# LayerNorm, then parallel 16-head attention and ternary-weight gated FFN, plus residual

A Trainium2 kernel in Tile, and a series of changes to it. Each change is traced through the code, then its result is given.

The kernel normalises 2048 rows of `x`, transposes them into `xnT`, rounds the three FFN weights to -1, 0 or 1, and adds the FFN output to the residual tiles `ys`. Attention then runs over 64 blocks, each one head and 512 queries, in four steps of 128 queries. At step `u`, `scores(u + LEAD)` makes logits on TensorE, their maximum on VectorE and the exponentials on ScalarE; the exponentials go through DRAM tiles `row` into `part`, `transposed` writes them to `pTs`, and `weighted` and `projected` form the output and add it to `ys`. The loop stands in `tc.manual_schedule()`, so each engine takes its work in code order. Tile supplies the semaphores and gives each tile one of its tag's slots, which is freed after the tile's last access.

## The reference

~~~python
import numpy as np
import jax
import jax.numpy as jnp
def _softmax(x, axis=-1):
    return jax.nn.softmax(x, axis=axis)
def _gelu(x):
    return jax.nn.gelu(x, approximate=True)
def _silu(x):
    return jax.nn.silu(x)
def _sigmoid(x):
    return jax.nn.sigmoid(x)
def _layernorm(x, axis=-1, eps=1e-05):
    m = jnp.mean(x, axis=axis, keepdims=True)
    v = jnp.var(x, axis=axis, keepdims=True)
    return (x - m) / jnp.sqrt(v + eps)
def _scatter_add(tgt, idx, src, axis=0):
    return tgt.at[idx].add(src)
def _segment_sum(src, seg, n):
    return jax.ops.segment_sum(src, seg, n)
kernel_name = 'mk_prb_d1_jaxref_r8_60bc6a'
def setup_inputs(seed: int=0):
    np.random.seed(seed)
    _w = jnp.asarray
    def _L0_attn_setup():
        import jax, jax.numpy as jnp
        import numpy as np
        H = 16
        D = 128
        key = jax.random.key(seed)
        k1, k2, k3 = jax.random.split(key, 3)
        B, S, dim = (2, 256, 256)
        x = jax.random.normal(k1, (B, S, dim), dtype=jnp.float32)
        Wqkv = jax.random.normal(k2, ((H + 2 * H) * D, dim), dtype=jnp.float32) * 0.02
        Wout = jax.random.normal(k3, (dim, H * D), dtype=jnp.float32) * 0.02
        return {'x': x, 'Wqkv': Wqkv, 'Wout': Wout}
    _L0_attn_in = _L0_attn_setup()
    def _L0_ffn_setup():
        import jax, jax.numpy as jnp
        import numpy as np
        EPS = 1e-08
        def _quantize(w):
            gamma = jnp.mean(jnp.abs(w))
            return jnp.clip(jnp.round(w / (gamma + EPS)), -1.0, 1.0)
        def _bitlinear(x, w):
            return jnp.matmul(x, _quantize(w).T)
        key = jax.random.key(seed)
        k1, k2, k3, k4 = jax.random.split(key, 4)
        d, h = (256, 704)
        x = jax.random.normal(k1, (4, 256, d), dtype=jnp.float32)
        w1 = jax.random.normal(k2, (h, d), dtype=jnp.float32)
        w2 = jax.random.normal(k3, (h, d), dtype=jnp.float32)
        w3 = jax.random.normal(k4, (d, h), dtype=jnp.float32)
        return {'x': x, 'w1': w1, 'w2': w2, 'w3': w3}
    _L0_ffn_in = _L0_ffn_setup()
    _d = {'L0_attn_x': _L0_attn_in['x'], 'L0_attn_Wqkv': _L0_attn_in['Wqkv'], 'L0_attn_Wout': _L0_attn_in['Wout'], 'L0_ffn_w1': _L0_ffn_in['w1'], 'L0_ffn_w2': _L0_ffn_in['w2'], 'L0_ffn_w3': _L0_ffn_in['w3']}
    _x0 = _d['L0_attn_x']
    _d['L0_attn_x'] = jax.random.normal(jax.random.fold_in(jax.random.key(seed), 1), (1, 2048, 256), dtype=_x0.dtype)
    del _x0
    return _d
def reference(L0_attn_x, L0_attn_Wqkv, L0_attn_Wout, L0_ffn_w1, L0_ffn_w2, L0_ffn_w3):
    def _L0_attn_ref(x, Wqkv, Wout):
        import jax, jax.numpy as jnp
        import numpy as np
        H = 16
        D = 128
        B, S, _ = x.shape
        qkv = jnp.einsum('bsd,ed->bse', x, Wqkv)
        qkv = qkv.reshape(B, S, 3 * H, D)
        q = qkv[:, :, :H]
        k = qkv[:, :, H:2 * H]
        v = qkv[:, :, 2 * H:]
        logits = jnp.einsum('bqhd,bkhd->bhqk', q, k) * D ** (-0.5)
        w = jax.nn.softmax(logits.astype(jnp.float32), axis=-1).astype(logits.dtype)
        out = jnp.einsum('bhqk,bkhd->bqhd', w, v).reshape(B, S, H * D)
        return jnp.einsum('bse,de->bsd', out, Wout)
    def _L0_ffn_ref(x, w1, w2, w3):
        import jax, jax.numpy as jnp
        import numpy as np
        EPS = 1e-08
        def _quantize(w):
            gamma = jnp.mean(jnp.abs(w))
            return jnp.clip(jnp.round(w / (gamma + EPS)), -1.0, 1.0)
        def _bitlinear(x, w):
            return jnp.matmul(x, _quantize(w).T)
        x1 = _bitlinear(x, w1)
        x2 = _bitlinear(x, w2)
        hidden = jax.nn.sigmoid(x1) * x2
        return _bitlinear(hidden, w3)
    x = L0_attn_x
    xn = _layernorm(x, axis=-1)
    x = x + _L0_attn_ref(xn, L0_attn_Wqkv, L0_attn_Wout) + _L0_ffn_ref(xn, L0_ffn_w1, L0_ffn_w2, L0_ffn_w3)
    return x
_drawn_inputs = setup_inputs
def setup_inputs(seed=0):
    import zlib
    import numpy as np
    out = dict(_drawn_inputs(seed))
    spreads = {}
    factors = {'L0_attn_Wqkv': 8.0, 'L0_attn_Wout': 8.0}
    for name, (base, spread) in spreads.items():
        noise = np.random.default_rng([zlib.crc32(name.encode()), seed]).standard_normal(out[name].shape)
        drawn = base * np.exp(spread * noise) if base else spread * noise
        out[name] = jnp.asarray(drawn.astype(out[name].dtype))
    for name, factor in factors.items():
        out[name] = (out[name] * factor).astype(out[name].dtype)
    return out
~~~

## The kernel

This version passes the check below.

~~~python
from contextlib import ExitStack
import concourse.bass as bass
import concourse.tile as tile
from concourse import mybir
from concourse.masks import make_identity
from concourse._compat import with_exitstack
F32 = mybir.dt.float32
AF = mybir.ActivationFunctionType
ALU = mybir.AluOpType
AX = mybir.AxisListType
LN_EPS = 1e-05
Q_EPS = 1e-08
@with_exitstack
def layernorm_attention_bitffn_kernel(
    ctx: ExitStack,
    tc: tile.TileContext,
    x: bass.AP,
    wqkvT: bass.AP,
    woutT: bass.AP,
    w1T: bass.AP,
    w2T: bass.AP,
    w3T: bass.AP,
    out: bass.AP,
):
    nc = tc.nc
    P = 128
    S, DM = x.shape
    FF = w1T.shape[1]
    D = P
    HD = woutT.shape[0]
    H = HD // D
    KC = DM // P
    QB = 512
    NB = S // QB
    TB = QB // P
    NKT = S // P
    KQ = NKT // TB
    HALF = S // 2
    FC = -(-FF // P)
    G = 2
    SCALE = D ** -0.5
    LEAD = TB + 2
    const = ctx.enter_context(tc.tile_pool(name="const", bufs=1))
    wpool = ctx.enter_context(tc.tile_pool(name="wpool", bufs=1))
    kvpool = ctx.enter_context(tc.tile_pool(name="kvpool", bufs=2))
    small = ctx.enter_context(tc.tile_pool(name="small", bufs=4))
    ps_s = ctx.enter_context(tc.tile_pool(name="ps_s", bufs=3, space=bass.MemoryType.PSUM))
    ps_av = ctx.enter_context(tc.tile_pool(name="ps_av", bufs=1, space=bass.MemoryType.PSUM))
    ps_m = ctx.enter_context(tc.tile_pool(name="ps_m", bufs=1, space=bass.MemoryType.PSUM))
    ident = const.tile([P, P], F32, tag="ident", name="ident")
    make_identity(nc, ident)
    ys = [const.tile([P, TB, DM], F32, tag=f"y{c}", name=f"y{c}") for c in range(NB)]
    xnT = const.tile([P, KC, S], F32, tag="xnT", name="xnT")
    for c in range(NB):
        nc.sync.dma_start(
            ys[c], x[c * QB : (c + 1) * QB, :].rearrange("(t p) d -> p t d", p=P)
        )
    weights = {}
    def load_weights(g: int, what: str):
        if what == "o":
            w = wpool.tile([P, G, DM], F32, tag="wo", name=f"wo{g}", bufs=2)
            src = woutT[g * G * D : (g + 1) * G * D, :].rearrange("(h p) e -> p h e", p=P)
        else:
            w = wpool.tile([P, KC, G * D], F32, tag=f"w{what}", name=f"w{what}{g}")
            lo = "qkv".index(what) * HD + g * G * D
            src = wqkvT[:, lo : lo + G * D].rearrange("(c p) e -> p c e", p=P)
        nc.sync.dma_start(w, src)
        weights[g, what] = w
    kTs, qTs, vs = {}, {}, {}
    xnT_k = xnT.rearrange("p d (k j r) -> p d j k r", j=P // 32, r=32)
    def k_piece(h: int, c: int):
        if c == 0:
            kTs[h] = kvpool.tile([P, S], F32, tag="kT", name=f"kT{h}")
        w = weights[h // G, "k"]
        pm = ps_m.tile([P, QB], F32, tag="m", name=f"pk{h}_{c}")
        for d in range(KC):
            nc.tensor.matmul(
                pm, w[:, d, bass.ts(h % G, D)], xnT_k[:, d, c],
                start=(d == 0), stop=(d == KC - 1),
            )
        nc.scalar.copy(kTs[h][:, bass.ts(c, QB)], pm)
    def q_piece(h: int, c: int):
        w = weights[h // G, "q"]
        pm = ps_m.tile([P, QB], F32, tag="m", name=f"pq{h}_{c}")
        for d in range(KC):
            nc.tensor.matmul(
                pm, w[:, d, bass.ts(h % G, D)], xnT[:, d, bass.ts(c, QB)],
                start=(d == 0), stop=(d == KC - 1),
            )
        qT = kvpool.tile([P, QB], F32, tag="qT", name=f"qT{h}_{c}", bufs=NB + 1)
        nc.scalar.activation(qT, pm, AF.Copy, scale=SCALE)
        qTs[h, c] = qT
    NV = NKT // 2
    def v_piece(g: int, i: int):
        w = weights[g, "v"]
        pm = ps_m.tile([P, 2, G * D], F32, tag="m", name=f"pv{g}_{i}")
        for j in range(2):
            for d in range(KC):
                nc.tensor.matmul(
                    pm[:, j, :], xnT[:, d, bass.ts(2 * i + j, P)], w[:, d, :],
                    start=(d == 0), stop=(d == KC - 1),
                )
        v = kvpool.tile([P, 2, G * D], F32, tag="v", name=f"v{g}_{i}", bufs=2 * NV)
        nc.scalar.copy(v, pm)
        vs[g, i] = v
    with tc.tile_pool(name="ffn", bufs=2) as fp, tc.tile_pool(name="ffw", bufs=1) as fw:
        w1s = fw.tile([P, KC, FF], F32, tag="w1", name="w1s")
        w2s = fw.tile([P, KC, FF], F32, tag="w2", name="w2s")
        w3s = fw.tile([P, FC, DM], F32, tag="w3", name="w3s")
        whole = FF // P
        rest = FF - whole * P
        for what in "vkqo":
            load_weights(0, what)
        nc.sync.dma_start(w1s, w1T.rearrange("(c p) f -> p c f", p=P))
        nc.sync.dma_start(w2s, w2T.rearrange("(c p) f -> p c f", p=P))
        if rest:
            nc.gpsimd.memset(w3s[:, whole, :], 0.0)
        nc.sync.dma_start(
            w3s[:, :whole, :], w3T[: whole * P, :].rearrange("(c p) e -> p c e", p=P)
        )
        if rest:
            nc.sync.dma_start(w3s[:rest, whole, :], w3T[whole * P :, :])
        for c in range(NB):
            y = ys[c]
            mv = small.tile([P, TB, 2], F32, tag="mv", name=f"mv{c}")
            for t in range(TB):
                st = small.tile([P, 6], F32, tag="st", name=f"st{c}_{t}")
                nc.vector.bn_stats(st, y[:, t, :])
                nc.vector.bn_aggr(mv[:, t, :], st)
            ve = small.tile([P, TB], F32, tag="ve", name=f"ve{c}")
            nc.vector.tensor_scalar(ve, mv[:, :, 1], LN_EPS, None, ALU.add)
            sd = small.tile([P, TB], F32, tag="sd", name=f"sd{c}")
            nc.scalar.activation(sd, ve, AF.Sqrt)
            r0 = small.tile([P, TB], F32, tag="r0", name=f"r0{c}")
            nc.vector.reciprocal(r0, sd)
            e0 = small.tile([P, TB], F32, tag="e0", name=f"e0{c}")
            nc.vector.tensor_tensor(e0, r0, r0, ALU.mult)
            nc.vector.tensor_tensor(e0, e0, ve, ALU.mult)
            nc.vector.tensor_scalar(e0, e0, -0.5, 1.5, ALU.mult, ALU.add)
            rstd = small.tile([P, TB], F32, tag="rstd", name=f"rstd{c}")
            nc.vector.tensor_tensor(rstd, r0, e0, ALU.mult)
            xn = fp.tile([P, TB, DM], F32, tag="xn", name=f"xn{c}")
            for t in range(TB):
                nc.vector.tensor_scalar(
                    xn[:, t, :], y[:, t, :], mv[:, t, 0:1], rstd[:, t : t + 1],
                    ALU.subtract, ALU.mult,
                )
            for d in range(KC):
                pt = ps_s.tile([P, 2, QB], F32, tag="s", name=f"pxn{c}_{d}")
                for t in range(TB):
                    nc.tensor.transpose(pt[:, 0, bass.ts(t, P)], xn[:, t, bass.ts(d, P)], ident)
                nc.scalar.copy(xnT[:, d, bass.ts(c, QB)], pt[:, 0])
        asum = fw.tile([P, 3], F32, tag="asum", name="asum")
        for i, w in enumerate((w1s, w2s, w3s)):
            nc.vector.tensor_reduce(
                asum[:, i : i + 1], w.rearrange("p c f -> p (c f)"), AX.X, ALU.add,
                apply_absolute_value=True,
            )
        ones = fw.tile([P, P], F32, tag="ones", name="ones")
        nc.gpsimd.memset(ones, 1.0)
        pg = ps_m.tile([P, QB], F32, tag="m", name="pg")
        nc.tensor.matmul(pg[:, :3], ones, asum, start=True, stop=True)
        pos = fw.tile([P, 3], F32, tag="pos", name="pos")
        neg = fw.tile([P, 3], F32, tag="neg", name="neg")
        nc.vector.tensor_scalar(
            pos, pg[:, :3], 0.5 / (FF * DM), 0.5 * Q_EPS, ALU.mult, ALU.add
        )
        nc.vector.tensor_scalar(neg, pos, -1.0, None, ALU.mult)
        for i, w in enumerate((w1s, w2s, w3s)):
            wf = w.rearrange("p c f -> p (c f)")
            low = fp.tile([P, FC * DM], F32, tag="low", name=f"low{i}", bufs=1)
            lo = low[:, : wf.shape[1]]
            nc.vector.tensor_scalar(lo, wf, neg[:, i : i + 1], None, ALU.is_lt)
            nc.vector.scalar_tensor_tensor(
                wf, wf, pos[:, i : i + 1], lo, ALU.is_gt, ALU.subtract
            )
        for c in range(NB):
            k_piece(0, c)
        q_piece(0, 0)
        for c in range(NB):
            hid = fp.tile([P, FC, QB], F32, tag="hid", name=f"hid{c}")
            for f in range(FC):
                m = min(P, FF - f * P)
                ph = ps_s.tile([P, 2, QB], F32, tag="s", name=f"ph{c}_{f}")
                for j, w in enumerate((w1s, w2s)):
                    for d in range(KC):
                        nc.tensor.matmul(
                            ph[:m, j, :], w[:, d, f * P : f * P + m], xnT[:, d, bass.ts(c, QB)],
                            start=(d == 0), stop=(d == KC - 1),
                        )
                sg = fp.tile([P, QB], F32, tag="sg", name=f"sg{c}_{f}")
                nc.scalar.activation(sg[:m], ph[:m, 0, :], AF.Sigmoid)
                nc.vector.tensor_tensor(hid[:m, f, :], sg[:m], ph[:m, 1, :], ALU.mult)
            for u in range(TB // 2):
                po = (ps_m, ps_av)[u % 2].tile(
                    [P, 2, DM], F32, tag=("m", "av")[u % 2], name=f"pf{c}_{u}"
                )
                for j in range(2):
                    t = 2 * u + j
                    for f in range(FC):
                        m = min(P, FF - f * P)
                        nc.tensor.matmul(
                            po[:, j, :], hid[:m, f, bass.ts(t, P)], w3s[:m, f, :],
                            start=(f == 0), stop=(f == FC - 1),
                        )
                nc.vector.tensor_tensor(
                    ys[c][:, 2 * u : 2 * u + 2, :], po, ys[c][:, 2 * u : 2 * u + 2, :], ALU.add
                )
    ppool = ctx.enter_context(tc.tile_pool(name="ppool", bufs=2))
    apool = ctx.enter_context(tc.tile_pool(name="apool", bufs=2))
    bounce = ctx.enter_context(tc.tile_pool(name="bounce", bufs=6, space=bass.MemoryType.DRAM))
    NQ = P // 32
    blocks = [(h, b) for h in range(H) for b in range(NB)]
    sums, rinvs, oTs, parts, pTs, avs = {}, {}, {}, {}, {}, {}
    def scores(v: int):
        n, t = divmod(v, TB)
        h, b = blocks[n]
        halves = []
        mx = small.tile([P, 2], F32, tag="mx", name=f"mx{v}")
        for i in range(2):
            s = ps_s.tile([P, HALF], F32, tag="s", name=f"s{v}_{i}")
            for j in range(HALF // QB):
                nc.tensor.matmul(
                    s[:, bass.ts(j, QB)], qTs[h, b][:, bass.ts(t, P)],
                    kTs[h][:, i * HALF + j * QB : i * HALF + (j + 1) * QB],
                    start=True, stop=True,
                )
            nc.vector.tensor_reduce(mx[:, i : i + 1], s, AX.X, ALU.max)
            halves.append(s)
        nm = small.tile([P, 1], F32, tag="nm", name=f"nm{v}")
        nc.vector.tensor_reduce(nm, mx, AX.X, ALU.max, negate=True)
        if t == 0:
            sums[n] = small.tile([P, TB, 2], F32, tag="sum", name=f"sum{n}")
        part = ppool.tile([P, NQ, S // NQ], F32, tag="part", name=f"part{v}", bufs=3)
        for i, s in enumerate(halves):
            p = ppool.tile([P, HALF], F32, tag="p", name=f"p{v}_{i}", bufs=3)
            nc.scalar.activation(
                p, s, AF.Exp, bias=nm, accum_out=sums[n][:, t, i : i + 1],
            )
            row = bounce.tile([P, HALF], F32, tag="row", name=f"row{v}_{i}")
            nc.scalar.dma_start(row, p)
            for j in range(NQ // 2):
                nc.sync.dma_start(
                    part[bass.ts(i * NQ // 2 + j, 32)],
                    row[:, bass.ts(j, S // NQ)].rearrange("(g r) x -> r g x", r=32),
                )
        parts[v] = part
    def inverses(n: int):
        ri = small.tile([P, TB], F32, tag="ri", name=f"ri{n}")
        nc.vector.tensor_tensor(ri, sums[n][:, :, 0], sums[n][:, :, 1], ALU.add)
        nc.vector.reciprocal(ri, ri)
        rinvs[n] = ri
    def transposed(v: int):
        n, t = divmod(v, TB)
        if t == 0:
            pTs[n] = apool.tile([P, TB, NQ, S // NQ], F32, tag="pT", name=f"pT{n}")
        part = parts.pop(v)
        for g in range(0, NQ, 2):
            nc.vector.transpose(pTs[n][:, t, g : g + 2], part[:, g : g + 2])
    def weighted(n: int, k: int):
        h, b = blocks[n]
        if k == 0:
            avs[n] = ps_av.tile([P, QB], F32, tag="av", name=f"av{n}")
        nc.tensor.matmul(
            avs[n], vs[h // G, k // 2][:, k % 2, bass.ts(h % G, D)],
            pTs[n].rearrange("p t g (k q) -> p (t g) k q", q=32)[:, :, k, :],
            start=(k == 0), stop=(k == NKT - 1),
        )
        if k == NKT - 1:
            oT = apool.tile([P, QB], F32, tag="oT", name=f"oT{n}", bufs=1)
            nc.scalar.copy(oT, avs.pop(n))
            oTs[n] = oT
    def projected(n: int, u: int):
        h, b = blocks[n]
        pm = ps_m.tile([P, 2, DM], F32, tag="m", name=f"po{n}_{u}")
        for j in range(2):
            nc.tensor.matmul(
                pm[:, j, :], oTs[n][:, bass.ts(2 * u + j, P)], weights[h // G, "o"][:, h % G, :],
                start=True, stop=True,
            )
        for j in range(2):
            t = 2 * u + j
            nc.vector.scalar_tensor_tensor(
                ys[b][:, t, :], pm[:, j, :], rinvs[n][:, t : t + 1], ys[b][:, t, :],
                ALU.mult, ALU.add,
            )
        if u == TB // 2 - 1 and h == H - 1:
            nc.sync.dma_start(
                out[b * QB : (b + 1) * QB, :].rearrange("(t p) d -> p t d", p=P), ys[b]
            )
    NBK = len(blocks)
    GB = G * NB
    with tc.manual_schedule():
        for u in range(-LEAD, NBK * TB):
            n, t = divmod(u, TB)
            v = u + LEAD
            if v < NBK * TB:
                scores(v)
                h, b = blocks[v // TB]
            if u < 0:
                if v < NB - 1:
                    q_piece(0, v + 1)
                for i in range(v * NV // (LEAD - 1), min(NV, (v + 1) * NV // (LEAD - 1))):
                    v_piece(0, i)
                if v == LEAD - 1 and H > G:
                    load_weights(1, "v")
            elif t == 0:
                if n // GB + 1 < H // G:
                    v_piece(n // GB + 1, n % GB)
            elif t == 1:
                if n:
                    inverses(n - 1)
                    projected(n - 1, 0)
                if n % GB == GB - 1 and n // GB + 2 < H // G:
                    load_weights(n // GB + 2, "v")
            elif t == 2:
                if n % GB == 1 and n // GB + 1 < H // G:
                    load_weights(n // GB + 1, "o")
            if v < NBK * TB and h + 1 < H:
                if v % TB == 0:
                    k_piece(h + 1, b)
                elif v % TB == 1:
                    q_piece(h + 1, b)
                if h % G == 0 and b == NB - 1 and h // G + 1 < H // G:
                    if v % TB == 2:
                        load_weights(h // G + 1, "k")
                    elif v % TB == 3:
                        load_weights(h // G + 1, "q")
            if u >= 0:
                for k in range(t * KQ, (t + 1) * KQ):
                    weighted(n, k)
            if v > 1 and v - 2 < NBK * TB:
                transposed(v - 2)
            if u >= 0 and t == 1 and n:
                projected(n - 1, 1)
        inverses(NBK - 1)
        for u in range(TB // 2):
            projected(NBK - 1, u)
def kernel(**inputs):
    import numpy as _np
    import concourse.bacc as _bacc
    import concourse.tile as _tile
    from concourse import mybir as _mybir
    from concourse.bass_utils import run_bass_kernel_spmd as _run
    x = _np.asarray(inputs["L0_attn_x"])
    laid = {
        "x": x.reshape(x.shape[1:]),
        "wqkvT": _np.asarray(inputs["L0_attn_Wqkv"]).T,
        "woutT": _np.asarray(inputs["L0_attn_Wout"]).T,
        "w1T": _np.asarray(inputs["L0_ffn_w1"]).T,
        "w2T": _np.asarray(inputs["L0_ffn_w2"]).T,
        "w3T": _np.asarray(inputs["L0_ffn_w3"]).T,
    }
    nc = _bacc.Bacc("TRN2", target_bir_lowering=False, num_devices=1)
    arrays, args = {}, []
    for name, a in laid.items():
        a = _np.ascontiguousarray(a)
        arrays[f"in_{name}_dram"] = a
        args.append(
            nc.dram_tensor(
                f"in_{name}_dram", a.shape, _mybir.dt.from_np(a.dtype), kind="ExternalInput"
            ).ap()
        )
    args.append(
        nc.dram_tensor(
            "out_0_dram", laid["x"].shape, _mybir.dt.from_np(x.dtype), kind="ExternalOutput"
        ).ap()
    )
    with _tile.TileContext(nc) as tc:
        layernorm_attention_bitffn_kernel(tc, *args)
    r = _run(nc, [arrays], core_ids=[0])
    return r.results[0]["out_0_dram"].reshape(x.shape)
~~~

## The check

Each version is built for the chip and then run in the instruction-level simulator with its race detector on. The run must end, and the outputs must be finite and agree with the reference within bounds. A version can fail by a data race (a PSUM bank conflict among them), a semaphore race, a deadlock, NaN or inf, wrong values, a read of memory that it has not written, or a refusal by the build. The simulator fills memory that was never written with NaN and refuses most reads of bytes that still belong to an earlier tile. Tile gives a tile its slot at its first write; tiles of one tag take their slots in the order in which the code first writes them, while other ready work may be reordered; a deadlock over slots is found when the kernel is built.

## Change 1, to the kernel above

~~~diff
--- before.py
+++ after.py
@@ -39,14 +39,14 @@
     FC = -(-FF // P)
     G = 2
     SCALE = D ** -0.5
-    LEAD = TB + 2
+    LEAD = TB + 1
     const = ctx.enter_context(tc.tile_pool(name="const", bufs=1))
-    wpool = ctx.enter_context(tc.tile_pool(name="wpool", bufs=1))
+    wpool = ctx.enter_context(tc.tile_pool(name="wpool", bufs=2))
     kvpool = ctx.enter_context(tc.tile_pool(name="kvpool", bufs=2))
     small = ctx.enter_context(tc.tile_pool(name="small", bufs=4))
-    ps_s = ctx.enter_context(tc.tile_pool(name="ps_s", bufs=3, space=bass.MemoryType.PSUM))
-    ps_av = ctx.enter_context(tc.tile_pool(name="ps_av", bufs=1, space=bass.MemoryType.PSUM))
-    ps_m = ctx.enter_context(tc.tile_pool(name="ps_m", bufs=1, space=bass.MemoryType.PSUM))
+    ps_s = ctx.enter_context(tc.tile_pool(name="ps_s", bufs=2, space=bass.MemoryType.PSUM))
+    ps_av = ctx.enter_context(tc.tile_pool(name="ps_av", bufs=2, space=bass.MemoryType.PSUM))
+    ps_m = ctx.enter_context(tc.tile_pool(name="ps_m", bufs=2, space=bass.MemoryType.PSUM))
     ident = const.tile([P, P], F32, tag="ident", name="ident")
     make_identity(nc, ident)
     ys = [const.tile([P, TB, DM], F32, tag=f"y{c}", name=f"y{c}") for c in range(NB)]
~~~

The change shortens `LEAD` from `TB + 2` to `TB + 1`, doubles the default buffers of `wpool`, and splits PSUM as two buffers each for `ps_s`, `ps_av` and `ps_m`. Two things are to be checked: whether `transposed` has written all `TB` parts of `pTs[n]` before the first `weighted(n, k)` reads them, and whether SBUF holds the larger `wpool` beside `kvpool`, `ppool` and `apool`.

`pTs[n]` has four parts, one per `transposed` call, and `weighted(n, k)` reads all four through `[:, :, k, :]`. Within a step `weighted` stands before `transposed(v - 2)`, which with `LEAD` = 5 is `transposed(u + 3)`. At `u` = 4n, `weighted(n, 0)` to `weighted(n, 3)` precede `transposed(4n + 3)` and read a part not yet written. This is a fault for a run to show, but the version must first be built.

Per partition, `const` takes 32.5 KiB: `ident` 0.5, `ys` 16, `xnT` 16. `wpool` takes 16 KiB, four tags of 2 KiB twice. `kvpool` takes 16 + 10 + 32 = 58, `small` about 1.4, `ppool` 24 + 12 = 36. With `ffn` and `ffw` closed, the sum is 143.9 KiB.

The Trainium skill (SBUF — State Buffer) gives about 208 KiB usable, which leaves some 64. `apool` asks for two `pT` tiles of 32 KiB and one `oT` of 2 KiB, 66 KiB in all. It cannot be placed, and the build stops there, ahead of any run.

Verdict: the build refuses it.

Result: the version was refused by the build.

~~~text
ValueError: Not enough space for pool "apool" with 66 kb per partition, max_allocated=0 in MemoryType.SB. There was 63.96875 kb per partition left
  Pool allocated at kernel.py:210
  line 370, in kernel: layernorm_attention_bitffn_kernel(tc, *args)
~~~

## Change 2, to the kernel above

~~~diff
--- before.py
+++ after.py
@@ -56,6 +56,7 @@
             ys[c], x[c * QB : (c + 1) * QB, :].rearrange("(t p) d -> p t d", p=P)
         )
     weights = {}
+    lead_in = True
     def load_weights(g: int, what: str):
         if what == "o":
             w = wpool.tile([P, G, DM], F32, tag="wo", name=f"wo{g}", bufs=2)
@@ -66,13 +67,18 @@
             src = wqkvT[:, lo : lo + G * D].rearrange("(c p) e -> p c e", p=P)
         nc.sync.dma_start(w, src)
         weights[g, what] = w
+    banks = []
+    def bank(shape, name: str):
+        pool, tag = ((ps_m, "m"), (ps_av, "av"))[len(banks) % 2] if lead_in else (ps_m, "m")
+        banks.append(name)
+        return pool.tile(shape, F32, tag=tag, name=name)
     kTs, qTs, vs = {}, {}, {}
     xnT_k = xnT.rearrange("p d (k j r) -> p d j k r", j=P // 32, r=32)
     def k_piece(h: int, c: int):
         if c == 0:
             kTs[h] = kvpool.tile([P, S], F32, tag="kT", name=f"kT{h}")
         w = weights[h // G, "k"]
-        pm = ps_m.tile([P, QB], F32, tag="m", name=f"pk{h}_{c}")
+        pm = bank([P, QB], f"pk{h}_{c}")
         for d in range(KC):
             nc.tensor.matmul(
                 pm, w[:, d, bass.ts(h % G, D)], xnT_k[:, d, c],
@@ -81,7 +87,7 @@
         nc.scalar.copy(kTs[h][:, bass.ts(c, QB)], pm)
     def q_piece(h: int, c: int):
         w = weights[h // G, "q"]
-        pm = ps_m.tile([P, QB], F32, tag="m", name=f"pq{h}_{c}")
+        pm = bank([P, QB], f"pq{h}_{c}")
         for d in range(KC):
             nc.tensor.matmul(
                 pm, w[:, d, bass.ts(h % G, D)], xnT[:, d, bass.ts(c, QB)],
@@ -93,7 +99,7 @@
     NV = NKT // 2
     def v_piece(g: int, i: int):
         w = weights[g, "v"]
-        pm = ps_m.tile([P, 2, G * D], F32, tag="m", name=f"pv{g}_{i}")
+        pm = bank([P, 2, G * D], f"pv{g}_{i}")
         for j in range(2):
             for d in range(KC):
                 nc.tensor.matmul(
@@ -208,14 +214,14 @@
                 )
     ppool = ctx.enter_context(tc.tile_pool(name="ppool", bufs=2))
     apool = ctx.enter_context(tc.tile_pool(name="apool", bufs=2))
-    bounce = ctx.enter_context(tc.tile_pool(name="bounce", bufs=6, space=bass.MemoryType.DRAM))
     NQ = P // 32
+    SP_DMAS = 10
     blocks = [(h, b) for h in range(H) for b in range(NB)]
     sums, rinvs, oTs, parts, pTs, avs = {}, {}, {}, {}, {}, {}
     def scores(v: int):
         n, t = divmod(v, TB)
         h, b = blocks[n]
-        halves = []
+        halves, ps = [], []
         mx = small.tile([P, 2], F32, tag="mx", name=f"mx{v}")
         for i in range(2):
             s = ps_s.tile([P, HALF], F32, tag="s", name=f"s{v}_{i}")
@@ -237,14 +243,16 @@
             nc.scalar.activation(
                 p, s, AF.Exp, bias=nm, accum_out=sums[n][:, t, i : i + 1],
             )
-            row = bounce.tile([P, HALF], F32, tag="row", name=f"row{v}_{i}")
-            nc.scalar.dma_start(row, p)
-            for j in range(NQ // 2):
-                nc.sync.dma_start(
-                    part[bass.ts(i * NQ // 2 + j, 32)],
-                    row[:, bass.ts(j, S // NQ)].rearrange("(g r) x -> r g x", r=32),
-                )
-        parts[v] = part
+            ps.append(p)
+        parts[v] = ps, part
+    def exchanged(v: int):
+        ps, part = parts[v]
+        for j in range(NQ):
+            for g in range(NQ):
+                (nc.scalar if NQ * j + g >= SP_DMAS else nc.sync).dma_start(
+                    part[bass.ts(j, 32), g, :],
+                    ps[j // 2][bass.ts(g, 32), bass.ts(j % 2, S // NQ)],
+                )
     def inverses(n: int):
         ri = small.tile([P, TB], F32, tag="ri", name=f"ri{n}")
         nc.vector.tensor_tensor(ri, sums[n][:, :, 0], sums[n][:, :, 1], ALU.add)
@@ -254,7 +262,7 @@
         n, t = divmod(v, TB)
         if t == 0:
             pTs[n] = apool.tile([P, TB, NQ, S // NQ], F32, tag="pT", name=f"pT{n}")
-        part = parts.pop(v)
+        part = parts.pop(v)[1]
         for g in range(0, NQ, 2):
             nc.vector.transpose(pTs[n][:, t, g : g + 2], part[:, g : g + 2])
     def weighted(n: int, k: int):
@@ -290,18 +298,28 @@
             )
     NBK = len(blocks)
     GB = G * NB
+    before = {1: [("q", 1)], 2: [("v", 2)], 5: [("v", 7)]}
+    after = {
+        0: [("v", 0)], 1: [("v", 1)], 2: [("v", 3), ("v", 4)], 3: [("v", 5), ("v", 6)],
+        4: [("q", 2)], 5: [("q", 3)],
+    }
+    def first_pieces(todo):
+        for what, i in todo:
+            (q_piece if what == "q" else v_piece)(0, i)
+    warm = small.tile([P, 1], F32, tag="warm", name="warm")
     with tc.manual_schedule():
+        nc.scalar.activation(warm, ident[:, 0:1], AF.Exp)
         for u in range(-LEAD, NBK * TB):
             n, t = divmod(u, TB)
             v = u + LEAD
+            lead_in = u < 0
+            if lead_in:
+                first_pieces(before.get(v, ()))
             if v < NBK * TB:
                 scores(v)
                 h, b = blocks[v // TB]
-            if u < 0:
-                if v < NB - 1:
-                    q_piece(0, v + 1)
-                for i in range(v * NV // (LEAD - 1), min(NV, (v + 1) * NV // (LEAD - 1))):
-                    v_piece(0, i)
+            if lead_in:
+                first_pieces(after[v])
                 if v == LEAD - 1 and H > G:
                     load_weights(1, "v")
             elif t == 0:
@@ -326,6 +344,8 @@
                         load_weights(h // G + 1, "k")
                     elif v % TB == 3:
                         load_weights(h // G + 1, "q")
+            if v < NBK * TB:
+                exchanged(v)
             if u >= 0:
                 for k in range(t * KQ, (t + 1) * KQ):
                     weighted(n, k)
~~~

The change replaces the DRAM `bounce` with direct copies in `exchanged`, alternates early pieces between `ps_m` and `ps_av`, reorders those pieces, and adds a `warm` activation. Two things are to be checked: whether `exchanged` fills all of `part` before `transposed` reads it and while `ps` keeps its slots, and whether `before` and `after` write each `qTs` and `vs` entry before its first reader.

`exchanged(v)` issues 16 copies with `j` and `g` from 0 to 3. Each writes `part[bass.ts(j, 32), g, :]`, so together they cover 128 partitions × 4 × 512 once. Both `Exp` calls stand earlier in the same step, and `transposed(v)` comes two steps later, so Tile makes it wait for all 16. Tag `p` has three slots: `p{v+1}_1` reuses that of `p{v}_0`, read by copies 0 to 7, and `p{v+2}_0` that of `p{v}_1`, read by copies 8 to 15. All of these are issued in step v, before those writes. `part{v}` takes the slot that `transposed(v - 3)` freed one step earlier.

The lead-in runs `v` from 0 to 5, and `after` has all six keys. `("q", 1)` precedes `scores(1)`, while `scores(4)` is its first reader. `("q", 2)` and `("q", 3)` come in steps 4 and 5, before `scores(8)` and `scores(12)`. The `"v"` entries name 0 to 7 once each, all before `u` = 0, where `weighted(0, 0)` first reads `vs`. Every reader finds its data. Each early piece is read by its own ScalarE instruction alone, which frees its `m` or `av` slot for the next.

Verdict: it passes the check.

Result: the version passed the check.

## Change 3, to the kernel above

~~~diff
--- before.py
+++ after.py
@@ -146,10 +146,10 @@
                     ALU.subtract, ALU.mult,
                 )
             for d in range(KC):
-                pt = ps_s.tile([P, 2, QB], F32, tag="s", name=f"pxn{c}_{d}")
+                pt = ps_m.tile([P, QB], F32, tag="m", name=f"pxn{c}_{d}")
                 for t in range(TB):
-                    nc.tensor.transpose(pt[:, 0, bass.ts(t, P)], xn[:, t, bass.ts(d, P)], ident)
-                nc.scalar.copy(xnT[:, d, bass.ts(c, QB)], pt[:, 0])
+                    nc.tensor.transpose(pt[:, bass.ts(t, P)], xn[:, t, bass.ts(d, P)], ident)
+                nc.scalar.copy(xnT[:, d, bass.ts(c, QB)], pt)
         asum = fw.tile([P, 3], F32, tag="asum", name="asum")
         for i, w in enumerate((w1s, w2s, w3s)):
             nc.vector.tensor_reduce(
~~~

The change moves the transposes of `xn` from two-bank `ps_s` tiles to one-bank `ps_m` tiles under tag `m`. Two things are to be checked: whether the four transposes into one bank of `pt` leave each other's columns intact until `nc.scalar.copy` reads them, and whether the single `m` slot is released by each `pxn` tile before the next tile of that tag is first written.

`pt` is `[P, QB]` in F32: 512 columns, 2 KiB, one bank. Transpose `t` writes `pt[:, bass.ts(t, P)]`, columns 128t to 128t + 127, so the four outputs are disjoint. The Trainium skill (PSUM — Partial Sum Buffer) states that opening a group clears the bank's written-bits and not its data, and that four 128×128 transposes in one bank are fine because nothing accumulates. `nc.scalar.copy(xnT[:, d, bass.ts(c, QB)], pt)` depends on all four, so it reads 512 intact columns.

Tag `m` has one slot. The code first writes eight `pxn` tiles, then `pg`, then the `pk`, `pq` and `pf` tiles. The only reader of each `pxn` tile is its copy, which waits for that tile's own four transposes and writes a region of `xnT` that no earlier instruction reads. It needs no later `m` tile, so it completes and frees the slot for the next first write. `pg` is likewise freed by the `tensor_scalar` that makes `pos`. The slot passes down the sequence without a circle.

Verdict: it passes the check.

Result: the version passed the check.
